# A change to a kernel

A Trainium2 kernel in raw Bass. Each change is traced through the code before it is run; then its result is given, and at the end why.

## The inputs

From the reference program:

~~~python
kernel_name = 'mk_seq_postln_d1_jaxref_r8_343fdb'
_drawn_inputs = setup_inputs
def setup_inputs(seed: int=0):
    np.random.seed(seed)
    _w = jnp.asarray
    def _L0_attn_setup():
        import jax, jax.numpy as jnp
        import numpy as np
        NUM_HEADS = 16
        HIDDEN = 128
        HEAD_DIM = HIDDEN // NUM_HEADS
        B, L = (2, 256)
        key = jax.random.key(seed)
        ks = jax.random.split(key, 5)
        scale = 1.0 / np.sqrt(HIDDEN)
        return {'x': jax.random.normal(ks[0], (B, L, HIDDEN), dtype=jnp.float32), 'Wq': jax.random.normal(ks[1], (HIDDEN, HIDDEN), dtype=jnp.float32) * scale, 'Wk': jax.random.normal(ks[2], (HIDDEN, HIDDEN), dtype=jnp.float32) * scale, 'Wv': jax.random.normal(ks[3], (HIDDEN, HIDDEN), dtype=jnp.float32) * scale, 'Wo': jax.random.normal(ks[4], (HIDDEN, HIDDEN), dtype=jnp.float32) * scale}
    _L0_attn_in = _L0_attn_setup()
    def _L0_ffn_setup():
        import jax, jax.numpy as jnp
        import numpy as np
        B, L, D = (2, 128, 128)
        HID, E, K = (256, 8, 2)
        key = jax.random.key(seed)
        ks = jax.random.split(key, 4)
        std = 0.02
        return {'x': jax.random.normal(ks[0], (B, L, D), dtype=jnp.float32), 'router_scale': jnp.ones((D,), dtype=jnp.float32), 'router_w': jax.random.normal(ks[1], (D, E), dtype=jnp.float32) * std, 'gating_w': jax.random.normal(ks[2], (E, 2, HID, D), dtype=jnp.float32) * std, 'linear_w': jax.random.normal(ks[3], (E, HID, D), dtype=jnp.float32) * std, 'per_expert_scale': jnp.ones((E,), dtype=jnp.float32)}
    _L0_ffn_in = _L0_ffn_setup()
    _d = {'L0_attn_x': _L0_attn_in['x'], 'L0_attn_Wq': _L0_attn_in['Wq'], 'L0_attn_Wk': _L0_attn_in['Wk'], 'L0_attn_Wv': _L0_attn_in['Wv'], 'L0_attn_Wo': _L0_attn_in['Wo'], 'L0_ffn_router_scale': _L0_ffn_in['router_scale'], 'L0_ffn_router_w': _L0_ffn_in['router_w'], 'L0_ffn_gating_w': _L0_ffn_in['gating_w'], 'L0_ffn_linear_w': _L0_ffn_in['linear_w'], 'L0_ffn_per_expert_scale': _L0_ffn_in['per_expert_scale']}
    _x0 = _d['L0_attn_x']
    _d['L0_attn_x'] = jax.random.normal(jax.random.fold_in(jax.random.key(seed), 1), (1, 2048, 128), dtype=_x0.dtype)
    del _x0
    return _d
def setup_inputs(seed=0):
    import zlib
    import numpy as np
    out = dict(_drawn_inputs(seed))
    spreads = {'L0_ffn_router_scale': (1.0, 0.6), 'L0_ffn_per_expert_scale': (1.0, 0.6)}
    factors = {'L0_attn_Wq': 3.459,
     'L0_ffn_router_w': 8.0,
     'L0_ffn_gating_w': 8.0,
     'L0_ffn_linear_w': 8.0}
    for name, (base, spread) in spreads.items():
        noise = np.random.default_rng([zlib.crc32(name.encode()), seed]).standard_normal(out[name].shape)
        drawn = base * np.exp(spread * noise) if base else spread * noise
        out[name] = jnp.asarray(drawn.astype(out[name].dtype))
    for name, factor in factors.items():
        out[name] = (out[name] * factor).astype(out[name].dtype)
    return out
~~~

## The kernel

This version passes the check below. Parts that the changes do not touch are left out, as marked.

~~~python
from contextlib import ExitStack
import concourse.bass as bass
from concourse import mybir
from concourse.alu_op_type import AluOpType as ALU
F32 = mybir.dt.float32
F32R = mybir.dt.float32r
I32 = mybir.dt.int32
U32 = mybir.dt.uint32
ACT = mybir.ActivationFunctionType
AX = mybir.AxisListType
P = 128
D = 128
T = 2048
CHUNKS = T // P
GROUP = 4
GROUPS = CHUNKS // GROUP
PAIR = 2
PAIRS = CHUNKS // PAIR
PE_PAIRS = (2, 4, 6)
POOL_PAIRS = (1, 3, 5, 7)
V_CHUNK = CHUNKS - 2
BATCHES = ((0, 1), (1, 3), (3, 5), (5, 7), (7, 8))
H, HD = 16, 8
HE = HD + 1
KV = H * HE * HD
HEADS = [(0, 6), (6, 12), (12, 16)]
E, K, HID = 8, 2, 256
HB = HID // P
REGION = T + P
SPARE = E * REGION
BUFS = 8
FULL = T * K // P
TILES = FULL + E - 1
ROUNDS, REST = divmod(TILES, BUFS)
NSPARE = TILES - FULL
PADS = E + NSPARE
ROW = D + 2
LN_EPS, RMS_EPS, DEN_MIN = 1e-5, 1e-6, 1e-6
BELOW = -3.0e38
CONST = {}
_at = 0
for _name, _n in (("tri", P), ("stri", P), ("ident", P), ("ones", P), ("block", H * HE), ("desc", GROUP * E),
                  ("tok", K * GROUP), ("ebase", E), ("tile", TILES), ("half", GROUP), ("pad", PADS)):
    CONST[_name] = (_at, _at + _n)
    _at += _n
NCONST = _at
class Steps:
    def __init__(self, eng, sem):
        self.eng, self.sem, self.base, self.n = eng, sem, 0, 0
    def start(self, base):
        self.base, self.n = base, 0
    def ready(self, last=0):
        self.eng.wait_ge(self.sem, self.base + self.n - last)
    def did(self, ins):
        ins.then_inc(self.sem, 1)
        self.n += 1
    def chain(self, ins):
        self.did(ins)
        self.ready()
def build(nc, xT, x, wqkv, wo, rw, rscale, pes, gate_w, lin_w, consts, out):
    zbuf = nc.dram_tensor("zbuf", (SPARE + NSPARE * P, ROW), F32, kind="Internal").ap()
    both = nc.dram_tensor("both", (K * T + PADS * P, D), F32, kind="Internal").ap()
    with ExitStack() as ctx:
        def sb(name, shape, dt=F32):
            return ctx.enter_context(nc.sbuf_tensor(name, shape, dt))
        def bank(name, shape):
            return ctx.enter_context(nc.psum_tensor(name, shape, F32))
        def sem(name):
            return ctx.enter_context(nc.semaphore(name))
        C = sb("C", [P, NCONST])
        def const(name):
            a, b = CONST[name]
            return C[:, a:b]
# ... lines 74 to 108 left out
        ysum = sb("ysum", [P, GROUP])
# ... lines 110 to 119 left out
        R = {n: sb("r_" + n, [P, GROUP, E]) for n in names}
# ... lines 121 to 158 left out
        s1, s2, res = pl[:, :, 0], pl[:, :, 1], pl[:, :, 0]
        fstat = sb("fstat", [P, CHUNKS, 6])
        fmv = sb("fmv", [P, CHUNKS, 2])
        fvar = sb("fvar", [P, CHUNKS])
        frs = sb("frs", [P, CHUNKS])
        fshift = sb("fshift", [P, CHUNKS])
        B = [bank(f"bank{i}", [P, 512]) for i in range(8)]
# ... lines 166 to 170 left out
        inter_ps, rank_ps = B[6][:, 0:H * HE], B[6][:, 256:256 + 2 * GROUP * E]
        y_ps, lg_ps = B[7][:, 0:D], B[7][:, 256:256 + GROUP * E]
        sum_ps = {g: B[i][:, 0:PAIR * D] for i, g in enumerate(PE_PAIRS)}
        gate_ps, zinT_ps, actT_ps, yout_ps = B[0:2], B[2:4], B[4:6], B[6:8]
        w_loaded = sem("w_loaded")
# ... lines 176 to 192 left out
        state_used = sem("state_used")
        inter_done = sem("inter_done")
        state_done = sem("state_done")
        inter_used = sem("inter_used")
        o_done = sem("o_done")
        oTp_done = sem("oTp_done")
        oT_done = sem("oT_done")
        y_done = sem("y_done")
        summed = sem("summed")
        den_done = sem("den_done")
        rden_done = sem("rden_done")
        y_used = sem("y_used")
        negm_done = sem("negm_done")
        ssq_done = sem("ssq_done")
        vare_done = sem("vare_done")
        rstd_done = sem("rstd_done")
        shift_done = sem("shift_done")
        z_done = sem("z_done")
        zsq_done = sem("zsq_done")
        v_z_done = sem("v_z_done")
        v_zsq_done = sem("v_zsq_done")
        zTp_done = sem("zTp_done")
        zT_done = sem("zT_done")
        lg_done = sem("lg_done")
        lgs_done = sem("lgs_done")
        zsqe_done = sem("zsqe_done")
        rrms_done = sem("rrms_done")
        dlog_done = sem("dlog_done")
        elog_done = sem("elog_done")
        ind_done = sem("ind_done")
        rank_done = sem("rank_done")
        rank_used = sem("rank_used")
        y_moved = sem("y_moved")
        rows_done = sem("rows_done")
        route_done = sem("route_done")
        scattered = sem("scattered")
        scattered2 = sem("scattered2")
        z_saved = sem("z_saved")
# ... lines 231 to 246 left out
        placed = [sem(f"placed{j}") for j in range(BUFS)]
        pl_loaded = [sem(f"pl_loaded{g}") for g in range(PAIRS)]
        s1_done = sem("s1_done")
        s1v_done = sem("s1v_done")
        s2_done = sem("s2_done")
        sum_done = sem("sum_done")
        fstat_done = sem("fstat_done")
        fmv_done = sem("fmv_done")
        fvar_done = sem("fvar_done")
        frs_done = sem("frs_done")
        fshift_done = sem("fshift_done")
        res_done = sem("res_done")
        res_v_done = sem("res_v_done")
# ... lines 260 to 263 left out
        def is_last(g):
            return isinstance(g, int) and g == GROUPS - 1
        def has_own(g):
            return isinstance(g, int) and g == GROUPS - 2
        def rows_of(g):
            return rows2 if has_own(g) else rows
        def slot_of(g):
            return slot2 if has_own(g) else slot
        def wait_for_rows(eng, g):
            if not has_own(g):
                eng.wait_ge(scattered, 16 * (K * GROUP * (g - 1 if is_last(g) else g) + 1))
        def total_of(g):
            c = slice(PAIR * g, PAIR * g + PAIR)
            return sum_ps[g].rearrange("p (c d) -> p c d", d=D) if g in PE_PAIRS else s2[:, c, :]
        def exists(g, m):
            return not isinstance(g, int) or 0 <= GROUP * g + m < CHUNKS
        def groups(eng, step, start=lambda g: None):
            for m in range(-2, 2):
                step(0, m, None)
            for m in range(2, 6):
                step(0, m, None)
            with eng.Fori(1, GROUPS - 1) as g:
                start(g)
                for m in range(2, 6):
                    step(g, m, m - 2)
            start(GROUPS - 1)
            for m in range(2, 6):
                step(GROUPS - 1, m, m - 2)
        def at(k):
            return slice(k, k + 1) if isinstance(k, int) else bass.ds(k, 1)
        def after(eng, signal, count):
            if not (isinstance(count, int) and count <= 0):
                eng.wait_ge(signal, count)
        def tiles(eng, *stages):
            def step(k, n, rounds=0):
                for lag, stage in stages:
                    if not isinstance(k, int) or 0 <= k - lag < TILES:
                        stage(k - lag, (n - lag) % BUFS, rounds + (n - lag) // BUFS)
            for k in range(REST):
                step(k, k)
            with eng.Fori(0, ROUNDS) as i:
                for b in range(BUFS):
                    step(BUFS * i + (REST + b), REST + b, i)
            for k in range(TILES, TILES + max(lag for lag, _ in stages)):
                step(k, k)
        block = ctx.enter_context(nc.Block())
        @block.sync
        def _(sp):
# ... lines 312 to 320 left out
            def save_z(g):
                if is_last(g):
                    sp.wait_ge(z_done, GROUP * g + GROUP // 2)
                    sp.wait_ge(v_z_done, GROUP // 2)
                else:
                    sp.wait_ge(z_done, GROUP * g + GROUP)
                sp.dma_start(zall[:, bass.ds(GROUP * g, GROUP), :], zs[:, :, :]).then_inc(z_saved, 16)
            def load(g):
                for j in range(GROUP):
                    n = GROUP * g + j
                    sp.wait_ge(qkv_done, n - GROUP + 1)
                    sp.dma_start(xTs[:, j, :], xT[:, bass.ds(n * P, P)]).then_inc(xT_loaded[j], 16)
                if not isinstance(g, int):
                    save_z(g - 2)
# ... lines 335 to 345 left out
            sp.wait_ge(pads_done, 1)
            end = sp.alloc_register("rows_end")
            for e in range(E):
                sp.reg_load(end, cnt_i[0:1, e:e + 1])
                at = sp.snap(end, min_val=0, max_val=SPARE - P)
                sp.dma_start(zbuf[bass.ds(at, P), :], pads[:, e, :]).then_inc(padded, 16)
            sp.dma_start(zbuf[SPARE:, :].rearrange("(b p) r -> p b r", p=P), pads[:, E:, :]).then_inc(padded, 16)
# ... lines 353 to 358 left out
            sp.wait_ge(padded, 16 * (E + 1))
            sp.wait_ge(scattered, 16 * (K * (CHUNKS - GROUP) + 1))
            sp.wait_ge(scattered2, 16 * K * GROUP)
            for b in range(BUFS):
# ... lines 363 to 366 left out
                    sp.reg_load(row, tile_r[0:1, bass.ds(k, 1)])
                    at = sp.snap(row, min_val=0, max_val=SPARE + (NSPARE - 1) * P)
                    sp.wait_ge(placed[b], 16 * i)
                    sp.dma_start(zin[:, b, :], zbuf[bass.ds(at, P), :]).then_inc(zin_loaded[b], 16)
            for k in range(BUFS * ROUNDS, TILES):
                b = k % BUFS
                sp.reg_load(row, tile_r[0:1, k:k + 1])
                at_row = sp.snap(row, min_val=0, max_val=SPARE + (NSPARE - 1) * P)
                sp.wait_ge(placed[b], 16 * ROUNDS)
                sp.dma_start(zin[:, b, :], zbuf[bass.ds(at_row, P), :]).then_inc(zin_loaded[b], 16)
            for b in range(BUFS):
                sp.wait_ge(placed[b], 16 * (ROUNDS + (b < REST)))
            for g in range(PAIRS):
                a = K * g * PAIR * P
                sp.dma_start(pl[:, g * PAIR:(g + 1) * PAIR, :, :].rearrange("p c k d -> p c (k d)"),
                             both[a:a + K * PAIR * P, :].rearrange("(c p k) d -> p c (k d)", p=P, k=K))\
                  .then_inc(pl_loaded[g], 16)
            for g in range(PAIRS):
                sp.wait_ge(res_done, PAIR * (g + 1) - (g == PAIRS - 1))
                if g == PAIRS - 1:
                    sp.wait_ge(res_v_done, 1)
                sp.dma_start(out[g * PAIR * P:(g + 1) * PAIR * P, :].rearrange("(c p) d -> p c d", p=P),
                             res[:, g * PAIR:(g + 1) * PAIR, :]).then_inc(stored, 16)
            sp.wait_ge(stored, 16 * PAIRS)
        @block.gpsimd
        def _(pool):
            pool.dma_start(w_r0[:, :], rw).then_inc(scattered, 16)
            pool.memset(v1[:, :, :], 1.0).then_inc(pool_set_up, 1)
            pool.memset(pads[:, :, :], 0.0).then_inc(pool_set_up, 1)
            pool.wait_ge(c_loaded, 16)
            pool.wait_ge(pool_set_up, 2)
            pool.tensor_copy(pads[:, :, D + 1].bitcast(I32), const("pad"))\
                .then_inc(pads_done, 1)
            def outer(g, m):
                n, s = GROUP * g + m, m % GROUP
                pool.wait_ge(phi_done, n + 1)
                after(pool, pre_done, 3 * (n - GROUP + 1))
                a = v1[:, s, :].rearrange("p (h e) -> p h e", e=HE).unsqueeze(3).to_broadcast([P, H, HE, HD])
                b = qk[:, s, D:2 * D].rearrange("p (h d) -> p h d", d=HD).unsqueeze(2).to_broadcast([P, H, HE, HD])
                pool.tensor_tensor(kv[:, s, :].rearrange("p (h e d) -> p h e d", e=HE, d=HD), a, b,
                                   ALU.mult).then_inc(kv_done, 1)
            def norm_pow(g):
                pool.wait_ge(vare_done, g + 1)
                pool.tensor_tensor(rstd[:, :], vare[:, :], const("half"), ALU.pow).then_inc(rstd_done, 1)
            def rms_pow(g):
                pool.wait_ge(zsqe_done, g + 1)
                pool.tensor_tensor(rrms[:, :], zsqe[:, :], const("half"), ALU.pow).then_inc(rrms_done, 1)
            def scatter(g, part=range(GROUP), of_rank=range(K)):
                pool.wait_ge(route_done, g + 1)
                for j in part:
                    pool.wait_ge(rows_done, GROUP * g + j + 1)
                    for r in of_rank:
                        c = r * GROUP + j
                        pool.indirect_dma_start(
                            zbuf, bass.IndirectOffsetOnAxis(ap=slot_of(g)[:, c:c + 1].bitcast(U32), axis=0),
                            rows_of(g)[:, j, r, :], None)\
                            .then_inc(scattered2 if has_own(g) else scattered, 16)
            def step(g, m, route):
                if route == 0:
# ... lines 426 to 436 left out
            for m in range(-2, 2):
                step(0, m, None)
            for g in range(GROUPS):
                for m in range(2, 6):
                    step(g, m, m - 2 if g else None)
            last = GROUPS - 1
            norm_pow(last)
            scatter(last - 1, (0,), (0,))
            rms_pow(last)
            scatter(last - 1, (0,), (1,))
            scatter(last - 1, (1, 2, 3))
            scatter(last)
            def place(k, b):
                pool.wait_ge(yout_done, k + 1)
                pool.sem_inc(scatter_go, 1)
                pool.indirect_dma_start(
                    both, bass.IndirectOffsetOnAxis(ap=zin[:, b, D + 1:D + 2].bitcast(U32), axis=0),
                    yout[:, b, :], None).then_inc(placed[b], 16)
            with pool.Fori(0, ROUNDS) as i:
                for b in range(BUFS):
                    place(BUFS * i + b, b)
            for k in range(BUFS * ROUNDS, TILES):
                place(k, k % BUFS)
            def power(n):
                a, b = (PAIR * g for g in BATCHES[n])
                pool.wait_ge(fvar_done, n + 1)
                pool.tensor_tensor(frs[:, a:b], fvar[:, a:b], const("half")[:, 0:b - a], ALU.pow)\
                    .then_inc(frs_done, 1)
            def add(g):
                c = slice(PAIR * g, PAIR * g + PAIR)
                pool.wait_ge(pl_loaded[g], 16)
                pool.tensor_tensor(s1[:, c, :], pl[:, c, 0, :], pl[:, c, 1, :], ALU.add).then_inc(s1_done, 1)
            add(1)
            add(3)
            power(0)
            add(5)
            power(1)
            add(7)
            power(2)
            power(3)
            power(4)
        @block.tensor
        def _(pe):
            def project(g, m):
                n = GROUP * g + m
                pe.wait_ge(xT_loaded[m % GROUP], 16 * (g + m // GROUP + 1))
                after(pe, act_in, 3 * n)
                pe.matmul(qkv_ps[:, 0:3 * D], xTs[:, m % GROUP, :], w_qkv[:, :], start=True, stop=True)\
                  .then_inc(qkv_done, 1)
            def prefix(g, m):
                n, s = GROUP * g + m, m % GROUP
                pe.wait_ge(phi_done, n + 1)
                after(pe, oT_done, n - 1)
                pe.transpose(qT_ps, qk[:, s, 0:D], const("ident")).then_inc(qTp_done, 1)
                pe.wait_ge(kv_done, n + 1)
                for b, (h0, h1) in enumerate(HEADS):
                    after(pe, pre_used, 3 * (n - 1) + b + 1 if not isinstance(g, int) or n else 0)
                    c0, c1 = h0 * HE * HD, h1 * HE * HD
                    pe.matmul(pre_ps[b][:, 0:c1 - c0], const("tri"), kv[:, s, c0:c1], start=True, stop=True)\
                      .then_inc(pre_done, 1)
            def state(g, m):
                n, s = GROUP * g + m, m % GROUP
                pe.wait_ge(state_used, n + 1)
                pe.matmul(state_ps, qk[:, s, D:2 * D], v1[:, s, :], start=False, stop=False,
                          skip_group_check=True).then_inc(state_done, 1)
                pe.wait_ge(qT_done, n + 1)
                after(pe, inter_used, n)
                pe.matmul(inter_ps, qT[:, m % 2, :], state_m[:, m % 2, :], start=True, stop=True)\
                  .then_inc(inter_done, 1)
            def turn_o(g, m):
                n = GROUP * g + m
                pe.wait_ge(o_done, n + 1)
                pe.wait_ge(qT_done, n + 2 if exists(g, m + 1) else CHUNKS)
                pe.transpose(oT_ps, o[:, m % 2, :], const("ident")).then_inc(oTp_done, 1)
            def put_out(g, m):
                n = GROUP * g + m
                after(pe, y_used, n)
                pe.matmul(y_ps, const("ident"), xs[:, at(n), :].rearrange("p c d -> p (c d)"),
                          start=True, stop=False)
                pe.wait_ge(oT_done, n + 1)
                pe.matmul(y_ps, oT[:, m % 2, :], w_o[:, :], start=False, stop=True).then_inc(y_done, 1)
            def turn_z(g):
                pe.wait_ge(z_done, GROUP * g + GROUP)
                for i in range(GROUP):
                    t = pe.transpose(turn_ps[:, i * P:(i + 1) * P], zs[:, i, :], const("ident"))
                t.then_inc(zTp_done, 1)
            def logits(g):
                pe.wait_ge(zT_done, g + 1)
                for i in range(GROUP):
                    t = pe.matmul(lg_ps[:, E * i:E * i + E], zT[:, i, :], w_r[:, :], start=True, stop=True)
                t.then_inc(lg_done, 1)
            def turn_last_z():
                pe.wait_ge(z_done, CHUNKS - GROUP // 2)
                for i in range(GROUP // 2):
                    t = pe.transpose(turn_ps[:, i * P:(i + 1) * P], zs[:, i, :], const("ident"))
                t.then_inc(zTp_done, 1)
                pe.wait_ge(v_z_done, GROUP // 2)
                pe.wait_ge(act_in, 3 * CHUNKS)
                for i in range(GROUP // 2, GROUP):
                    t = pe.transpose(qkv_ps[:, i * P:(i + 1) * P], zs[:, i, :], const("ident"))
                t.then_inc(zTp_done, 1)
            def last_logits():
                for i in range(GROUP):
                    if i % (GROUP // 2) == 0:
                        pe.wait_ge(zT_done, GROUPS + i // (GROUP // 2))
                    t = pe.matmul(lg_ps[:, E * i:E * i + E], zT[:, i, :], w_r[:, :], start=True, stop=True)
                t.then_inc(lg_done, 1)
            def ranks(g):
                pe.wait_ge(ind_done, g + 1)
                flat = R["ind"][:, :, :].rearrange("p c e -> p (c e)")
                n = GROUP * E
                pe.matmul(rank_ps[:, 0:n], const("stri"), flat, start=True, stop=True).then_inc(rank_done, 1)
                pe.matmul(rank_ps[:, n:2 * n], const("ones"), flat, start=True, stop=True).then_inc(rank_done, 1)
            def clear_state():
                pe.wait_ge(c_loaded, 16)
                pe.wait_ge(set_up, 1)
                pe.matmul(state_ps, zero[:, 0:P], zero[:, :], start=True, stop=False, skip_group_check=True)\
                  .then_inc(state_zero, 1)
            pe.wait_ge(w_loaded, 16)
            def step(g, m, route):
                if route == 2:
                    if exists(g, m - 1):
                        prefix(g, m - 1)
                    if exists(g, m + 2):
                        project(g, m + 2)
                    pe.wait_ge(qT_done, GROUP * g + m if exists(g, m - 1) else CHUNKS)
                    turn_z(g - 1)
                    if exists(g, m - 1):
                        state(g, m - 1)
                    pe.wait_ge(y_used, GROUP * g + m - 2 if exists(g, m - 3) else CHUNKS)
                    logits(g - 1)
                    if exists(g, m - 2):
# ... lines 569 to 603 left out
            def look_up(k, b):
                pe.reg_load(expert[b % 4], tile_e[0:1, at(k)])
            def expert_of(b):
                return pe.snap(expert[b % 4], min_val=0, max_val=E - 1)
            def turn_in(k, b, rnd):
                pe.wait_ge(zin_loaded[b], 16 * (rnd + 1))
                pe.transpose(zinT_ps[b % 2][:, 0:P], zin[:, b, 0:D], const("ident")).then_inc(zinTp_done, 1)
            def gates(k, b, rnd):
                e = expert_of(b)
                hi, lo = w_hi[:, bass.ds(e, 1), :], w_lo[:, bass.ds(e, 1), :]
                hi, lo = (w.rearrange("p e h -> p (e h)") for w in (hi, lo))
                pe.wait_ge(zin_lo_done, k + 1)
                g = gate_ps[b % 2][:, :]
                pe.matmul(g, zin_hi[:, b % 2, :], hi, start=True, stop=False)
                pe.matmul(g, zin_hi[:, b % 2, :], lo, start=False, stop=False)
                pe.matmul(g, zin_lo[:, b % 2, :], hi, start=False, stop=True).then_inc(gate_done, 1)
                if not isinstance(k, int) or k + 1 < TILES:
                    look_up(k + 1, b + 1)
            def output(k, b, rnd):
                e = expert_of(b)
                pe.wait_ge(actT_done, k + 1)
                for h in range(HB):
                    mm = pe.matmul(yout_ps[b % 2][:, 0:D], actT[:, b % 2, h, :],
                                   w_l[:, bass.ds(e * (HB * D) + h * D, D)], start=(h == 0), stop=(h == HB - 1))
                mm.then_inc(yp_done, 1)
            def turn_act(k, b, rnd):
                pe.wait_ge(act_done, k + 1)
                for h in range(HB):
                    mm = pe.transpose(actT_ps[b % 2][:, h * P:(h + 1) * P], act[:, b % 2, h * P:(h + 1) * P],
                                      const("ident"))
                mm.then_inc(actTp_done, 1)
# ... lines 635 to 641 left out
            pe.wait_ge(yout_done, TILES)
            for g in PE_PAIRS:
                c = slice(PAIR * g, PAIR * g + PAIR)
                pe.matmul(sum_ps[g], const("ident"), zall[:, c, :].rearrange("p c d -> p (c d)"),
                          start=True, stop=False)
            for g in PE_PAIRS:
                c = slice(PAIR * g, PAIR * g + PAIR)
                pe.wait_ge(pl_loaded[g], 16)
                pe.matmul(sum_ps[g], const("ident"), pl[:, c, 0, :], start=False, stop=False)
                pe.matmul(sum_ps[g], const("ident"), pl[:, c, 1, :], start=False, stop=True).then_inc(sum_done, 1)
        @block.scalar
        def _(ac):
            def inputs(g, m):
                n = GROUP * g + m
                ac.wait_ge(qkv_done, n + 1)
                after(ac, phi_done, n - 1)
                ac.activation(eqk[:, m % 2, :], qkv_ps[:, 0:2 * D], ACT.Exp).then_inc(act_in, 1)
                ac.activation(rqk[:, m % 2, :], qkv_ps[:, 0:2 * D], ACT.Relu).then_inc(act_in, 1)
                after(ac, state_done, n - GROUP + 1)
                after(ac, kv_done, n - GROUP + 1)
                ac.activation(v1[:, m % GROUP, :].rearrange("p (h e) -> p h e", e=HE)[:, :, 0:HD],
                              qkv_ps[:, 2 * D:3 * D].rearrange("p (h d) -> p h d", d=HD),
                              ACT.Copy).then_inc(act_in, 1)
            def copy_qT(g, m):
                n = GROUP * g + m
                ac.wait_ge(qTp_done, n + 1)
                after(ac, inter_done, n - 1)
                ac.copy(qT[:, m % 2, :], qT_ps).then_inc(qT_done, 1)
            def copy_oT(g, m):
                n = GROUP * g + m
                ac.wait_ge(oTp_done, n + 1)
                after(ac, y_done, n - 1)
                ac.copy(oT[:, m % 2, :], oT_ps).then_inc(oT_done, 1)
            def copy_y(g, m, aside):
                n, s = GROUP * g + m, m % GROUP
                ac.wait_ge(y_done, n + 1)
                after(ac, negm_done, g + m // GROUP)
                ac.activation(y[:, GROUP if aside else s, :], y_ps, ACT.Identity, accum_out=ysum[:, s:s + 1]).then_inc(y_used, 1)
            def spread(g, chunks=range(GROUP)):
                ac.wait_ge(negm_done, g + 2 if is_last(g) and GROUP - 1 in chunks else g + 1)
                after(ac, y_moved, g)
                for i in chunks:
                    after(ac, ssq_done, GROUP * g + i)
                    ac.activation(junk[:, 0, :], y[:, i, :], ACT.Square, bias=negm[:, i:i + 1],
                                  accum_out=ssq[:, i:i + 1]).then_inc(ssq_done, 1)
            def normalise(g, chunks=range(GROUP)):
                ac.wait_ge(shift_done, g + 1)
                ac.wait_ge(rstd_done, g + 1)
                after(ac, rows_done, GROUP * g)
                ac.wait_ge(z_saved, 16 * (g + 1))
                for i in chunks:
                    ac.activation(zs[:, i, :], y[:, i, :], ACT.Identity, bias=shift[:, i:i + 1],
                                  scale=rstd[:, i:i + 1]).then_inc(z_done, 1)
            def move_y(g):
                ac.wait_ge(z_done, GROUP * g + GROUP)
                ac.wait_ge(y_used, GROUP * g + GROUP + 1)
                ac.copy(y[:, 0, :], y[:, GROUP, :]).then_inc(y_moved, 1)
            def squares(g, chunks=range(GROUP)):
                for i in chunks:
                    ac.wait_ge(z_done, GROUP * g + i + 1)
                    after(ac, zsq_done, GROUP * g + i)
                    ac.activation(junk[:, 1, :], zs[:, i, :], ACT.Square,
                                  accum_out=zsq[:, i:i + 1]).then_inc(zsq_done, 1)
            def copy_zT(g):
                ac.wait_ge(zTp_done, g + 1)
                ac.copy(zT[:, :, :].rearrange("p c t -> p (c t)"), turn_ps[:, :]).then_inc(zT_done, 1)
            def copy_last_zT():
                for half, turned in enumerate((turn_ps, qkv_ps)):
                    chunks = slice(half * GROUP // 2, (half + 1) * GROUP // 2)
                    ac.wait_ge(zTp_done, GROUPS + half)
                    ac.copy(zT[:, chunks, :].rearrange("p c t -> p (c t)"),
                            turned[:, chunks.start * P:chunks.stop * P]).then_inc(zT_done, 1)
            def copy_logits(g):
                ac.wait_ge(lg_done, g + 1)
                ac.copy(lgs[:, :, :].rearrange("p c e -> p (c e)"), lg_ps).then_inc(lgs_done, 1)
            def fill_rows(g):
                if is_last(g):
                    ac.wait_ge(v_z_done, GROUP // 2)
                wait_for_rows(ac, g)
                for i in range(GROUP):
                    ac.activation(rows_of(g)[:, i, :, 0:D], zs[:, i, :].unsqueeze(1).to_broadcast([P, K, D]),
                                  ACT.Copy).then_inc(rows_done, 1)
            def exp_logits(g):
                ac.wait_ge(dlog_done, g + 1)
                ac.activation(R["elog"][:, :, :], R["dlog"][:, :, :], ACT.Exp).then_inc(elog_done, 1)
            def split_weights(i):
                ac.wait_ge(wg_loaded[i], 16)
                for e in range(i * E // GROUP, (i + 1) * E // GROUP):
                    ac.copy(w_hi[:, e, :], w_g[:, e, :]).then_inc(w_hi_done, 1)
            ac.preload_act_table_set("exp_and_others")
            ac.wait_ge(pool_set_up, 1)
            def step(g, m, route):
# ... lines 734 to 772 left out
                if route == 3:
                    if is_last(g):
                        spread(g, (3,))
                    else:
                        fill_rows(g - 1)
                if isinstance(g, int) and g == 0 and m >= 2:
# ... lines 779 to 782 left out
            normalise(last, ahead)
            squares(last, ahead)
            copy_last_zT()
            copy_logits(last)
            exp_logits(last)
            ac.preload_act_table_set("gelu_apprx_tanh_and_others")
            fill_rows(last)
            def split_zin(k, b, rnd):
                ac.wait_ge(zinTp_done, k + 1)
                ac.copy(zin_hi[:, b % 2, :], zinT_ps[b % 2][:, 0:P]).then_inc(zin_hi_done, 1)
            def gelu_gate(k, b, rnd):
                ac.wait_ge(gate_done, k + 1)
                ac.activation(gelu[:, b % 2, :], gate_ps[b % 2][:, 0:HID], ACT.Gelu_apprx_tanh).then_inc(gelu_done, 1)
            def copy_actT(k, b, rnd):
                ac.wait_ge(actTp_done, k + 1)
                ac.copy(actT[:, b % 2, :, :].rearrange("p h t -> p (h t)"), actT_ps[b % 2][:, 0:HID])\
                  .then_inc(actT_done, 1)
            tiles(ac, (0, split_zin), (1, gelu_gate), (2, copy_actT))
            for n, (first, end) in enumerate(BATCHES):
                ac.wait_ge(fshift_done, n + 1)
                ac.wait_ge(frs_done, n + 1)
                for g in range(first, end):
                    for j in range(PAIR):
                        i = PAIR * g + j
                        if i != V_CHUNK:
                            ac.activation(res[:, i, :], total_of(g)[:, j, :], ACT.Identity, bias=fshift[:, i:i + 1],
                                          scale=frs[:, i:i + 1]).then_inc(res_done, 1)
        @block.vector
        def _(ve):
            st = Steps(ve, dve_steps)
            ve.memset(zero[:, :], 0.0).then_inc(set_up, 1)
            ve.wait_ge(c_loaded, 16)
            ve.tensor_copy(tok[:, :], const("tok")).then_inc(set_up, 1)
            ve.wait_ge(wr_loaded, 32)
            ve.wait_ge(scattered, 16)
            ve.wait_ge(z_saved, 16)
            ve.tensor_scalar(w_r[:, :], w_r0[:, :], w_rs[:, 0:1], None, ALU.mult).then_inc(set_up, 1)
            st.chain(ve.tensor_copy(base[:, 0, :], const("ebase")))
            lead = st.n
            def heads(t, n=H):
                return t.rearrange("p (h e) -> p h e", e=HE)
            def features(g, m):
                n, s = GROUP * g + m, m % GROUP
                ve.wait_ge(act_in, 3 * (n + 1))
                after(ve, state_done, n - GROUP + 1)
                after(ve, kv_done, n - GROUP + 1)
                ve.scalar_tensor_tensor(out=qk[:, s, :], in0=eqk[:, m % 2, :], scalar=1.0, in1=rqk[:, m % 2, :],
                                        op0=ALU.min, op1=ALU.add).then_inc(phi_done, 1)
            def mask_state(g, m):
                n = GROUP * g + m
                if isinstance(g, int) and n < 1:
                    ve.wait_ge(state_zero, 1)
                else:
                    ve.wait_ge(state_done, n)
                after(ve, inter_done, n - 1)
                ve.tensor_tensor(state_m[:, m % 2, :], state_ps, const("block"), ALU.mult).then_inc(state_used, 1)
            def attend(g, m, between):
                n, s = GROUP * g + m, m % GROUP
                q = qk[:, s, 0:D].rearrange("p (h d) -> p h d", d=HD)
                for b, (h0, h1) in enumerate(HEADS):
                    ve.wait_ge(pre_done, 3 * n + b + 1)
                    if b == 0:
# ... lines 845 to 847 left out
                    ve.tensor_tensor(
                        prod[:, h0 * HE * HD:h1 * HE * HD].rearrange("p (h e d) -> p h e d", e=HE, d=HD),
                        pre_ps[b][:, 0:cols].rearrange("p (h e d) -> p h e d", e=HE, d=HD),
                        q[:, h0:h1, :].unsqueeze(2).to_broadcast([P, nh, HE, HD]), ALU.mult).then_inc(pre_used, 1)
                    between(b)
                ve.wait_ge(pre_used, 3 * (n + 1))
# ... lines 854 to 867 left out
                ve.wait_ge(inter_used, n + 1)
                ve.tensor_scalar(den[:, :], heads(num2[:, :])[:, :, HD], DEN_MIN, None, ALU.max).then_inc(den_done, 1)
                between(6)
                ve.wait_ge(den_done, n + 1)
# ... lines 872 to 875 left out
                ve.tensor_tensor(o[:, m % 2, :].rearrange("p (h d) -> p h d", d=HD), heads(num2[:, :])[:, :, 0:HD],
                                 rden[:, :].unsqueeze(2).to_broadcast([P, H, HD]), ALU.mult).then_inc(o_done, 1)
                between(8)
            def by_token(t):
                return t.unsqueeze(2).to_broadcast([P, GROUP, E])
            def by_rank(t):
                return t.unsqueeze(1).to_broadcast([P, K, GROUP, E])
            def tt(out, a, b, op, last=0):
                st.ready(last)
                st.did(ve.tensor_tensor(out, a, b, op))
            def ts(out, a, s1, s2, op0, op1=None, last=0):
                st.ready(last)
                st.did(ve.tensor_scalar(out, a, s1, s2, op0) if op1 is None else
                       ve.tensor_scalar(out, a, s1, s2, op0, op1))
            def reduce(out, a, op, last=0):
                st.ready(last)
                st.did(ve.tensor_reduce(out, a, AX.X, op))
            def inverse(out, a, last=0):
                st.ready(last)
                st.did(ve.reciprocal(out, a))
            def copy(out, a, last=0):
                st.ready(last)
                st.did(ve.tensor_copy(out, a))
            desc = const("desc").rearrange("p (c e) -> p c e", e=E)
            A = {n: t[:, :, :] for n, t in R.items()} | {n: t[:, :] for n, t in R1.items()}
            rank_of, tot_of = rank[:, 0], rank[:, 1]
            def mean(g, a, b):
                ve.wait_ge(y_used, GROUP * g + b)
                ve.tensor_scalar(negm[:, a:b], ysum[:, a:b], -1.0 / D, None, ALU.mult).then_inc(negm_done, 1)
            def mean_and_variance(g, i):
                if i == 1:
                    mean(g, 0, GROUP)
                if i == 4:
                    ve.wait_ge(ssq_done, GROUP * g + GROUP)
                    ve.tensor_scalar(vare[:, :], ssq[:, :], 1.0 / D, LN_EPS, ALU.mult, ALU.add)\
                      .then_inc(vare_done, 1)
                if i == 8:
                    ve.wait_ge(rstd_done, g + 1)
                    ve.wait_ge(negm_done, g + 2 if is_last(g) else g + 1)
                    ve.tensor_tensor(shift[:, :], negm[:, :], rstd[:, :], ALU.mult).then_inc(shift_done, 1)
            def choose(g, i):
                if i == 1:
# ... lines 918 to 920 left out
                    else:
                        ve.wait_ge(zsq_done, GROUP * g + GROUP)
                    ve.tensor_scalar(zsqe[:, :], zsq[:, :], D * RMS_EPS, None, ALU.add).then_inc(zsqe_done, 1)
                if i == 3:
                    ve.wait_ge(lgs_done, g + 1)
# ... lines 926 to 993 left out
            def normalise_behind():
                ve.wait_ge(shift_done, GROUPS)
                ve.wait_ge(rows_done, CHUNKS - GROUP)
                ve.wait_ge(z_saved, 16 * GROUPS)
                for i in behind:
                    ve.tensor_scalar(zs[:, i, :], y[:, i, :], rstd[:, i:i + 1], shift[:, i:i + 1], ALU.mult,
                                     ALU.add).then_inc(v_z_done, 1)
            def squares_behind():
                for i in behind:
                    ve.wait_ge(v_z_done, i - GROUP // 2 + 1)
                    if i > GROUP // 2:
                        ve.wait_ge(v_zsq_done, i - GROUP // 2)
                    ve.scalar_tensor_tensor(out=junk[:, 0, :], in0=zs[:, i, :], scalar=1.0, in1=zs[:, i, :],
                                            op0=ALU.mult, op1=ALU.mult,
                                            accum_out=zsq[:, i:i + 1]).then_inc(v_zsq_done, 1)
            parts = (mean_and_variance, lambda g, i: None, choose, weigh_and_place)
            def step(g, m, route):
                def between(i):
                    if route == 2 and i == 5 and is_last(g):
                        mean(g, 0, GROUP - 1)
                    if route is not None:
                        parts[route](g - 1, i)
# ... lines 1016 to 1033 left out
            ROUTE_STEPS = 12 + 21
# ... lines 1035 to 1052 left out
            for by, nxt in ((1, cumA), (2, cumB), (4, cumC)):
                st.did(ve.tensor_copy(nxt[:, 0:by], cum[:, 0:by]))
                st.chain(ve.tensor_tensor(nxt[:, by:E], cum[:, by:E], cum[:, 0:E - by], ALU.add))
                cum = nxt
            st.chain(ve.tensor_scalar(skip[:, :], ntile[:, :], float(-P), float(REGION), ALU.mult, ALU.add))
            a, b = CONST["tile"]
            num_t = C[0:1, a:b]
            tt(past[:, :, :], cum[0:1, :].unsqueeze(1).to_broadcast([1, TILES, E]),
               num_t.unsqueeze(2).to_broadcast([1, TILES, E]), ALU.is_le)
            st.ready()
            tt(pskip[:, :, :], past[:, :, :], skip[0:1, :].unsqueeze(1).to_broadcast([1, TILES, E]), ALU.mult)
            st.ready()
            st.chain(ve.tensor_reduce(te_f[:, :], past[:, :, :], AX.X, ALU.add))
            st.chain(ve.tensor_reduce(tr_f[:, :], pskip[:, :, :], AX.X, ALU.add))
            st.chain(ve.tensor_scalar(te_g[:, :], te_f[:, :], float(E - 1), None, ALU.min))
            st.chain(ve.tensor_copy(tile_e[:, :], te_g[:, :]))
            st.chain(ve.scalar_tensor_tensor(out=tr_g[:, :], in0=num_t, scalar=float(P), in1=tr_f[:, :],
                                             op0=ALU.mult, op1=ALU.add))
            ve.tensor_copy(tile_r[:, :], tr_g[:, :]).then_inc(table_done, 1)
            ve.wait_ge(table_done, 1)
# ... lines 1073 to 1076 left out
            def rest_zin(k, b, rnd):
                ve.wait_ge(zin_hi_done, k + 1)
                ve.tensor_tensor(zin_lo[:, b % 2, :], zinT_ps[b % 2][:, 0:P], zin_hi[:, b % 2, :].bitcast(F32),
                                 ALU.subtract).then_inc(zin_lo_done, 1)
            def activate(k, b, rnd):
                ve.wait_ge(gelu_done, k + 1)
                ve.scalar_tensor_tensor(out=act[:, b % 2, :], in0=gelu[:, b % 2, :], scalar=zin[:, b, D:D + 1],
                                        in1=gate_ps[b % 2][:, HID:2 * HID], op0=ALU.mult, op1=ALU.mult)\
                  .then_inc(act_done, 1)
            def take(k, b, rnd):
                ve.wait_ge(yp_done, k + 1)
                ve.tensor_copy(yout[:, b, :], yout_ps[b % 2][:, 0:D]).then_inc(yout_done, 1)
            tiles(ve, (0, rest_zin), (3, take), (1, activate))
            ve.wait_ge(z_saved, 16 * (GROUPS + 1))
            def total(g):
                c = slice(PAIR * g, PAIR * g + PAIR)
                if g in POOL_PAIRS:
                    ve.wait_ge(s1_done, POOL_PAIRS.index(g) + 1)
                else:
                    ve.wait_ge(pl_loaded[g], 16)
                    ve.tensor_tensor(s1[:, c, :], pl[:, c, 0, :], pl[:, c, 1, :], ALU.add).then_inc(s1v_done, 1)
                    ve.wait_ge(s1v_done, 1)
                ve.tensor_tensor(s2[:, c, :], s1[:, c, :], zall[:, c, :], ALU.add).then_inc(s2_done, 1)
            def statistics(g):
                if g in PE_PAIRS:
                    ve.wait_ge(sum_done, PE_PAIRS.index(g) + 1)
                else:
                    ve.wait_ge(s2_done, sum(h not in PE_PAIRS for h in range(g + 1)))
                for j in range(PAIR):
                    ve.bn_stats(fstat[:, PAIR * g + j, :], total_of(g)[:, j, :]).then_inc(fstat_done, 1)
            def aggregate(g):
                ve.wait_ge(fstat_done, PAIR * (g + 1))
                for i in range(PAIR * g, PAIR * g + PAIR):
                    ve.bn_aggr(fmv[:, i, :], fstat[:, i, :]).then_inc(fmv_done, 1)
            def variances(n):
                a, b = (PAIR * g for g in BATCHES[n])
                ve.wait_ge(fmv_done, b)
                ve.tensor_scalar(fvar[:, a:b], fmv[:, a:b, 1], LN_EPS, None, ALU.add).then_inc(fvar_done, 1)
            def shifts(n):
                a, b = (PAIR * g for g in BATCHES[n])
                ve.wait_ge(frs_done, n + 1)
                ve.scalar_tensor_tensor(out=fshift[:, a:b], in0=fmv[:, a:b, 0], scalar=-1.0, in1=frs[:, a:b],
                                        op0=ALU.mult, op1=ALU.mult).then_inc(fshift_done, 1)
            ends = [end for _, end in BATCHES]
            for g in range(PAIRS + 1):
                if g < PAIRS and g not in PE_PAIRS:
                    total(g)
                if g:
                    aggregate(g - 1)
                if g < PAIRS:
                    statistics(g)
                if g in ends:
                    variances(ends.index(g))
                if g - 1 in ends:
                    shifts(ends.index(g - 1))
            for n in range(len(ends)):
                if ends[n] + 1 > PAIRS:
                    shifts(n)
            ve.wait_ge(fshift_done, len(BATCHES))
            ve.tensor_scalar(res[:, V_CHUNK, :], s2[:, V_CHUNK, :], frs[:, V_CHUNK:V_CHUNK + 1],
                             fshift[:, V_CHUNK:V_CHUNK + 1], ALU.mult, ALU.add).then_inc(res_v_done, 1)
def constants():
    import numpy as np
    c = np.zeros((P, NCONST), np.float32)
    i = np.arange(P)
    def put(name, v):
        a, b = CONST[name]
        c[:, a:b] = v
    put("tri", i[:, None] <= i[None, :])
    put("stri", i[:, None] < i[None, :])
    put("ident", np.eye(P))
    put("ones", 1.0)
    put("block", (i[:, None] // HD) == (np.arange(H * HE)[None, :] // HE))
    put("desc", np.tile(E - np.arange(E), GROUP)[None, :])
    put("tok", K * i[:, None] + (np.arange(K)[:, None] + K * P * np.arange(GROUP)[None, :]).reshape(1, -1))
    put("ebase", (np.arange(E) * REGION)[None, :])
    put("tile", np.arange(TILES)[None, :])
    put("half", -0.5)
    put("pad", K * T + i[:, None] + P * np.arange(PADS)[None, :])
    return c
def kernel(**inputs):
# ... lines 1158 to 1177 left out
    args = [nc.dram_tensor("in_" + k, v.shape, F32, kind="ExternalInput").ap() for k, v in arrays.items()]
    out = nc.dram_tensor("out_0", (T, D), F32, kind="ExternalOutput").ap()
# ... lines 1180 to 1183 left out
~~~

## The check

Each version is built for the chip and then run in the instruction-level simulator with its race detector on. The run must end, and the outputs must be finite and agree with the reference within bounds. A version can fail by a data race, a semaphore race, a deadlock, NaN or inf, wrong values, a read of memory that it has not written, or a refusal by the build. The simulator fills memory that was never written with NaN and refuses most reads of bytes that still belong to an earlier tile. The race detector takes semaphore waits and drains, with what follows from them, as order. Queue order serves between TensorE's matmuls and transposes, except in the row-tile case below; on another engine it does not order a compute instruction's write after an earlier compute instruction's read, whatever the distance. It also counts as data races, when nothing orders them, two engines on one PSUM bank and 32-partition quadrant, reads included; two matmuls from different row tiles of one tiling mode into one bank and quadrant; and two Pool instructions in which different Q7 cores both read or both write the same 16 partitions, the cores being counted from each operand's start partition. A wait on an engine's compute instruction covers its earlier compute instructions. Most reads of SBUF or PSUM bytes last written under another tensor's name are refused, padding included.

## Change 1, to the kernel above

~~~diff
--- before.py
+++ after.py
@@ -16,10 +16,9 @@
 GROUPS = CHUNKS // GROUP
 PAIR = 2
 PAIRS = CHUNKS // PAIR
-PE_PAIRS = (2, 4, 6)
-POOL_PAIRS = (1, 3, 5, 7)
+PE_PAIRS = (3, 5, 7)
+POOL_PAIRS = (1, 2, 4, 6)
 V_CHUNK = CHUNKS - 2
-BATCHES = ((0, 1), (1, 3), (3, 5), (5, 7), (7, 8))
 H, HD = 16, 8
 HE = HD + 1
 KV = H * HE * HD
@@ -457,24 +456,19 @@
                     place(BUFS * i + b, b)
             for k in range(BUFS * ROUNDS, TILES):
                 place(k, k % BUFS)
-            def power(n):
-                a, b = (PAIR * g for g in BATCHES[n])
-                pool.wait_ge(fvar_done, n + 1)
-                pool.tensor_tensor(frs[:, a:b], fvar[:, a:b], const("half")[:, 0:b - a], ALU.pow)\
-                    .then_inc(frs_done, 1)
+            def power(g):
+                c = slice(PAIR * g, PAIR * g + PAIR)
+                pool.wait_ge(fvar_done, g + 1)
+                pool.tensor_tensor(frs[:, c], fvar[:, c], const("half")[:, 0:PAIR], ALU.pow).then_inc(frs_done, 1)
             def add(g):
                 c = slice(PAIR * g, PAIR * g + PAIR)
                 pool.wait_ge(pl_loaded[g], 16)
                 pool.tensor_tensor(s1[:, c, :], pl[:, c, 0, :], pl[:, c, 1, :], ALU.add).then_inc(s1_done, 1)
-            add(1)
-            add(3)
-            power(0)
-            add(5)
-            power(1)
-            add(7)
-            power(2)
-            power(3)
-            power(4)
+            for g in range(PAIRS + 2):
+                if g in POOL_PAIRS:
+                    add(g)
+                if g >= 2:
+                    power(g - 2)
         @block.tensor
         def _(pe):
             def project(g, m):
@@ -798,15 +792,14 @@
                 ac.copy(actT[:, b % 2, :, :].rearrange("p h t -> p (h t)"), actT_ps[b % 2][:, 0:HID])\
                   .then_inc(actT_done, 1)
             tiles(ac, (0, split_zin), (1, gelu_gate), (2, copy_actT))
-            for n, (first, end) in enumerate(BATCHES):
-                ac.wait_ge(fshift_done, n + 1)
-                ac.wait_ge(frs_done, n + 1)
-                for g in range(first, end):
-                    for j in range(PAIR):
-                        i = PAIR * g + j
-                        if i != V_CHUNK:
-                            ac.activation(res[:, i, :], total_of(g)[:, j, :], ACT.Identity, bias=fshift[:, i:i + 1],
-                                          scale=frs[:, i:i + 1]).then_inc(res_done, 1)
+            for g in range(PAIRS):
+                ac.wait_ge(fshift_done, g + 1)
+                ac.wait_ge(frs_done, g + 1)
+                for j in range(PAIR):
+                    i = PAIR * g + j
+                    if i != V_CHUNK:
+                        ac.activation(res[:, i, :], total_of(g)[:, j, :], ACT.Identity, bias=fshift[:, i:i + 1],
+                                      scale=frs[:, i:i + 1]).then_inc(res_done, 1)
         @block.vector
         def _(ve):
             st = Steps(ve, dve_steps)
@@ -1095,7 +1088,7 @@
                 else:
                     ve.wait_ge(pl_loaded[g], 16)
                     ve.tensor_tensor(s1[:, c, :], pl[:, c, 0, :], pl[:, c, 1, :], ALU.add).then_inc(s1v_done, 1)
-                    ve.wait_ge(s1v_done, 1)
+                    ve.wait_ge(s1v_done, sum(h not in PE_PAIRS + POOL_PAIRS for h in range(g + 1)))
                 ve.tensor_tensor(s2[:, c, :], s1[:, c, :], zall[:, c, :], ALU.add).then_inc(s2_done, 1)
             def statistics(g):
                 if g in PE_PAIRS:
@@ -1108,32 +1101,28 @@
                 ve.wait_ge(fstat_done, PAIR * (g + 1))
                 for i in range(PAIR * g, PAIR * g + PAIR):
                     ve.bn_aggr(fmv[:, i, :], fstat[:, i, :]).then_inc(fmv_done, 1)
-            def variances(n):
-                a, b = (PAIR * g for g in BATCHES[n])
-                ve.wait_ge(fmv_done, b)
-                ve.tensor_scalar(fvar[:, a:b], fmv[:, a:b, 1], LN_EPS, None, ALU.add).then_inc(fvar_done, 1)
-            def shifts(n):
-                a, b = (PAIR * g for g in BATCHES[n])
-                ve.wait_ge(frs_done, n + 1)
-                ve.scalar_tensor_tensor(out=fshift[:, a:b], in0=fmv[:, a:b, 0], scalar=-1.0, in1=frs[:, a:b],
+            def variances(g):
+                c = slice(PAIR * g, PAIR * g + PAIR)
+                ve.wait_ge(fmv_done, PAIR * (g + 1))
+                ve.tensor_scalar(fvar[:, c], fmv[:, c, 1], LN_EPS, None, ALU.add).then_inc(fvar_done, 1)
+            def shifts(g):
+                c = slice(PAIR * g, PAIR * g + PAIR)
+                ve.wait_ge(frs_done, g + 1)
+                ve.scalar_tensor_tensor(out=fshift[:, c], in0=fmv[:, c, 0], scalar=-1.0, in1=frs[:, c],
                                         op0=ALU.mult, op1=ALU.mult).then_inc(fshift_done, 1)
-            ends = [end for _, end in BATCHES]
-            for g in range(PAIRS + 1):
+            for g in range(PAIRS + 3):
                 if g < PAIRS and g not in PE_PAIRS:
                     total(g)
-                if g:
+                if 1 <= g <= PAIRS:
                     aggregate(g - 1)
                 if g < PAIRS:
                     statistics(g)
-                if g in ends:
-                    variances(ends.index(g))
-                if g - 1 in ends:
-                    shifts(ends.index(g - 1))
-            for n in range(len(ends)):
-                if ends[n] + 1 > PAIRS:
-                    shifts(n)
-            ve.wait_ge(fshift_done, len(BATCHES))
-            ve.tensor_scalar(res[:, V_CHUNK, :], s2[:, V_CHUNK, :], frs[:, V_CHUNK:V_CHUNK + 1],
+                if 1 <= g <= PAIRS:
+                    variances(g - 1)
+                if g >= 3:
+                    shifts(g - 3)
+            ve.wait_ge(fshift_done, PAIRS)
+            ve.tensor_scalar(res[:, V_CHUNK, :], total_of(PAIRS - 1)[:, 0, :], frs[:, V_CHUNK:V_CHUNK + 1],
                              fshift[:, V_CHUNK:V_CHUNK + 1], ALU.mult, ALU.add).then_inc(res_v_done, 1)
 def constants():
     import numpy as np
~~~

### Trace

1. The diff, hunk by hunk.
   - Constants: `PE_PAIRS` becomes (3, 5, 7), `POOL_PAIRS` becomes (1, 2, 4, 6), and `BATCHES` goes. `V_CHUNK` stays at 14. This touches `sum_ps`, `total_of`, `s1` and `s2`.
   - GpSimd: `power(g)` works on one pair. The explicit add/power list becomes a loop over 10 trips. It touches `fvar`, `frs`, `s1`, `fvar_done`, `frs_done` and `s1_done`.
   - ScalarE: the final loop waits per pair on `fshift_done` and `frs_done`, reads `total_of(g)` and writes `res`.
   - VectorE `total`: the wait on `s1v_done` becomes a count.
   - VectorE `variances`/`shifts`: per pair, in a loop of 11 trips.
   - VectorE tail: waits for `fshift_done` 8. The last op reads `total_of(PAIRS - 1)[:, 0, :]` in place of `s2[:, V_CHUNK, :]`.

2. Constants and banks. `sum_ps = {g: B[i][:, 0:PAIR * D] for i, g in enumerate(PE_PAIRS)}` gives pair 3 bank 0, pair 5 bank 1 and pair 7 bank 2. These are the same three banks as before, each with 256 fp32 columns, under new pair numbers. TensorE issues the zall matmuls for 3, 5, 7 with `start=True`, then the two `pl` matmuls each after `pl_loaded[g]`, incrementing `sum_done` to 1, 2, 3. Each open group has its own bank, so no `start` clears another group's bits. The entry wait `pe.wait_ge(yout_done, TILES)` is unchanged, and it follows the last tile's use of gate and zinT banks as far as the printed chain shows. Lines between `turn_act` and that wait are left out. Nothing suspicious comes from the bank choice itself.

3. Which pairs go where? Pair 0 is in neither tuple, so VectorE adds it. Pairs 1, 2, 4, 6 are GpSimd adds, and 3, 5, 7 are TensorE sums. Every pair is covered once. `total` runs only for 0, 1, 2, 4, 6. In its else branch only g=0 arrives, where `sum(h not in PE_PAIRS + POOL_PAIRS for h in range(1))` is 1; one increment of `s1v_done` meets it. The count agrees.

4. Could the GpSimd and VectorE loops deadlock? GpSimd order: add(1); add(2), power(0); power(1); add(4), power(2); power(3); add(6), power(4); power(5); power(6); power(7). VectorE trips:
   - g=0: total(0), statistics(0), with `s2_done` wanted at 1.
   - g=1: total(1) needs `s1_done` 1, then aggregate(0), statistics(1), variances(0), giving `fvar_done` 1.
   - g=2: total(2) needs `s1_done` 2, and add(2) precedes power(0). variances(1) follows.
   - g=3: statistics(3) needs `sum_done` 1; variances(2); shifts(0) needs `frs_done` 1, supplied by power(0).
   - g=4: total(4) needs `s1_done` 3. add(4) sits after power(1), which needs `fvar_done` 2, reached in trip 2.
   - g=6: total(6) needs `s1_done` 4. add(6) sits after power(3), which needs `fvar_done` 4, reached by variances(3) in trip 4.
   - g=8: aggregate(7), variances(7), shifts(5). g=10: shifts(7) needs `frs_done` 8, and power(7) needs only `fvar_done` 8.
   No cycle appears; all waits are reachable.

5. Do the remaining VectorE counts cover their data? `statistics` waits on `s2_done` with counts 1, 2, 3, 4, 5 for g = 0, 1, 2, 4, 6, matching the number of totals issued. `aggregate(g)` waits for `fstat_done` 2(g+1), with two bn_stats per pair. `variances(g)` waits for `fmv_done` 2(g+1). `shifts(g)` reads `frs` after `frs_done` g+1, and `fmv` is covered by the same engine's earlier `fmv_done` wait. `const("half")[:, 0:PAIR]` is 2 of 4 columns. Each closes on its own wait.

6. ScalarE output loop. For pair g it waits `fshift_done` g+1 and `frs_done` g+1. The source is `s2` for non-PE pairs and PSUM for 3, 5, 7. `fshift_done` g+1 follows VectorE's statistics on that pair, so the VectorE bn_stats reads of bank 0 and bank 1 are ordered before ScalarE's reads of those banks. For pair 7, bn_stats reads of bank 2 come before shifts(7), so those are ordered also. `res_done` totals 15, as SP's `PAIR * (g + 1) - (g == PAIRS - 1)` expects.

7. The VectorE tail. `total_of(PAIRS - 1)` is `total_of(7)`. Since 7 is in `PE_PAIRS`, it returns `sum_ps[7]`, columns 0:256 of `B[2]`, and chunk 0 is columns 0:128. The values are right: `V_CHUNK` 14 is the first chunk of pair 7. The new PSUM operand is legal, with one tensor input in PSUM and SBUF scalars. Who else reads bank 2 at that moment? ScalarE, at g=7, skips i=14 and runs i=15: `ac.activation(res[:, i, :], total_of(g)[:, j, :], ...)` with j=1, columns 128:256 of the same `B[2]`, all 128 partitions.

8. Is there an order between these two reads? VectorE's read follows `ve.wait_ge(fshift_done, PAIRS)`. ScalarE's read follows `ac.wait_ge(fshift_done, g + 1)` with value 8 and `frs_done` 8. Both are released by the same increment, from shifts(7). After that, the activation increments `res_done` and the VectorE op increments `res_v_done`; only SP waits on either, at its store of pair 7. ScalarE does not wait for `res_v_done` and VectorE does not wait for `res_done`. So neither precedes the other. The Trainium skill's PSUM page says ScalarE and VectorE accesses to one bank and quadrant collide, reads against reads at disjoint columns included. The check counts that as a data race.

9. Was this separate in the earlier version? There pair 7 was a GpSimd pair, so chunk 14 came from `s2` and chunk 15 also from `s2` in SBUF, where two readers do no harm. Moving pair 7 into PSUM created the conflict. The writes to `res` themselves are disjoint columns 14 and 15.

10. Weighing. Waits, counts, operands and values close. The one fault is the unordered ScalarE and VectorE reads of bank 2, released by a common increment, with no edge on any schedule. It comes at the very end, after nothing else has failed. The forecast is a PSUM bank conflict reported as a data race.

Verdict before the run: it fails with a data race (chance of passing: 4 in 100).

### Result

The version failed with a data race.

~~~text
PsumBankConflict: PSUM bank conflict (core 0): Activation READ(bank2) and the earlier DVE READ(bank2) both use PSUM bank 2, partitions 0-31, and nothing orders them: the earlier instruction is DVE instruction #533 and engine Activation is only synchronized with DVE instructions through #532.
Prior Instruction I-3443 : DVE TensorScalarPtr wait:S[fshift_done]>=8 out=[dt.float32@pl_set+3584:[[4096, 128], [1, 128]]] in=[dt.float32@bank2_set:[[512, 128], [1, 128]], dt.float32@frs_set+14:[[16, 128], [1, 1]], dt.float32@fshift_set+14:[[16, 128], [1, 1]]] op0=AluOpType.mult reverse0=False op1=AluOpType.add reverse1=False apply_transpose=False is_tensor_scalar_addr=False is_scalar_tensor_tensor=False is_tensor_tensor_scan=False negate_second_output=False  update:S[res_v_done]++1
Current Instruction I-2421 : ACT Activation wait:S[frs_done]>=8 out=[dt.float32@pl_set+3840:[[4096, 128], [1, 128]]] in=[dt.float32@bank2_set+128:[[512, 128], [1, 128]], dt.float32@fshift_set+15:[[16, 128], [1, 1]], dt.float32@frs_set+15:[[16, 128], [1, 1]], 0] func=ActivationFunctionType.Identity  update:S[res_done]++1
~~~

## Trying a fix

Steps 7 and 8 found it: I-3443 is the VectorE read of `total_of(PAIRS - 1)[:, 0, :]`, I-2421 the activation on chunk 15, both in bank 2. The repair can order them; one wait on `res_done` does, keeping the pairs and the PSUM source.

~~~diff
--- before.py
+++ after.py
@@ -1123,4 +1123,5 @@
                     shifts(g - 3)
             ve.wait_ge(fshift_done, PAIRS)
+            ve.wait_ge(res_done, CHUNKS - 1)
             ve.tensor_scalar(res[:, V_CHUNK, :], total_of(PAIRS - 1)[:, 0, :], frs[:, V_CHUNK:V_CHUNK + 1],
                              fshift[:, V_CHUNK:V_CHUNK + 1], ALU.mult, ALU.add).then_inc(res_v_done, 1)
~~~

ScalarE increments `res_done` 15 times, skipping only `V_CHUNK`, so the count `CHUNKS - 1` comes with the completion of chunk 15's activation. That read then precedes the VectorE read. ScalarE waits only for `fshift_done` 8 and `frs_done` 8, both supplied earlier, and never for `res_v_done`, so no cycle forms. A fault hidden behind this one has little room, since only the last store to `out` follows. A pass is expected. Chance of passing: 95 in 100.

The patched version passed the check.

The run confirms that ordering the two bank 2 reads removes the conflict and lets the outputs agree; the patched version was not run on a chip. The wait cures the fault. It gives up the overlap of VectorE's chunk 14 with ScalarE's chunk 15 and keeps the whole change. A ScalarE wait on `res_v_done` 1 before chunk 15 would be another place to mend.

## Why change 1 failed

Rule, from the check and confirmed by the message: two engines on one PSUM bank and quadrant need an order, reads included. Two waits released by one increment give none between the instructions that follow them.

A chip would be harmed when the reads overlap: the Trainium skill's PSUM page measured ScalarE-read with VectorE-read at disjoint columns as `PSUM_COLLISION`, and colliding readers mostly get wrong data. This kernel on a chip: not run.

The trace in hindsight. Steps 7 and 8 decided it. The 15 in step 6 holds, and the repair's count rests on it. The patched version ran to its end, which agrees with step 4's finding of no deadlock, and its outputs agreed with the reference, as step 7 expected of the values. Step 2 rested in part on left-out lines before `pe.wait_ge(yout_done, TILES)`.

To carry over. When a change moves a buffer from SBUF to PSUM, list every engine that touches its bank and check that accesses by two engines to one bank and quadrant are ordered, reads against reads included, even at disjoint columns.
